# A change to a kernel

A Trainium2 kernel in Tile for eight cores. Each change is traced through the code before it is run; then its result is given, and at the end why.

## The inputs

From the reference program:

~~~python
kernel_name = 'mk_seq_postln_d1_jaxref_r8_d91f28'
~~~

The reference program's inputs, by name, type and shape, before any split over the cores:

~~~text
L0_attn_x: bfloat16 [8, 512, 256]
L0_attn_w_qkv: bfloat16 [256, 768]
L0_attn_w_out: bfloat16 [256, 256]
L0_ffn_gate_w: bfloat16 [16, 256]
L0_ffn_gate_b: bfloat16 [16]
L0_ffn_w1: bfloat16 [16, 176, 256]
L0_ffn_b1: bfloat16 [16, 176]
L0_ffn_w2: bfloat16 [16, 256, 176]
L0_ffn_b2: bfloat16 [16, 256]
L0_ffn_w3: bfloat16 [16, 176, 256]
L0_ffn_b3: bfloat16 [16, 176]
L0_ffn_ws1: bfloat16 [352, 256]
L0_ffn_bs1: bfloat16 [352]
L0_ffn_ws2: bfloat16 [256, 352]
L0_ffn_bs2: bfloat16 [256]
L0_ffn_ws3: bfloat16 [352, 256]
L0_ffn_bs3: bfloat16 [352]
~~~

## The kernel

This version passes the check below.

~~~python
import concourse.bass as bass
import concourse.tile as tile
from concourse import mybir
BF = mybir.dt.bfloat16
F32 = mybir.dt.float32
FH = mybir.dt.float16
AF = mybir.ActivationFunctionType
ALU = mybir.AluOpType
AX = mybir.AxisListType
NT = 25
def input_shard_spec():
    return {"L0_attn_x": (("core_a", "core_b", "hbm"), None, None)}
def kernel(tc, ins, outs):
    nc = tc.nc
    x2 = ins["L0_attn_x"][:, :, :].rearrange("a s d -> (a s) d")
    out = outs[0]
    PE, DVE, ACT, POOL, SP = nc.tensor, nc.vector, nc.scalar, nc.gpsimd, nc.sync
    with tc.sbuf_pool(name="const", bufs=1) as cp, tc.sbuf_pool(name="work", bufs=2) as wk, \
            tc.tile_pool(name="dr", bufs=1, space=bass.MemoryType.DRAM) as dp, \
            tc.psum_pool(name="ps", bufs=1) as ps:
        xT = cp.tile([128, 2, 512], BF, name="xT")
        wq = cp.tile([128, 2, 768], BF, name="wq")
        SP.dma_start_transpose(out=xT[:], in_=x2)
        wqd = ins["L0_attn_w_qkv"][:, :].rearrange("(k p) c -> p k c", p=128)
        ACT.dma_start(out=wq[:, :, 0:512], in_=wqd[:, :, 0:512])
        ACT.dma_start(out=wq[:, :, 512:768], in_=wqd[:, :, 512:768])
        wo = cp.tile([128, 2, 256], BF, name="wo")
        ACT.dma_start(out=wo[:], in_=ins["L0_attn_w_out"][:, :].rearrange("(k p) c -> p k c", p=128))
        bn = cp.tile([128, 128], BF, name="bn")
        b2a = cp.tile([17, 256], BF, name="b2a")
        gb = cp.tile([128, 16], BF, name="gb")
        gwT = cp.tile([128, 2, 16], BF, name="gwT")
        w1T = cp.tile([128, 2, 3168], BF, name="w1T")
        w3T = cp.tile([128, 2, 3168], BF, name="w3T")
        w2T = cp.tile([128, NT, 2, 128], BF, name="w2T")
        w2n = [cp.tile([128, 3200], BF, name=f"w2n{i}") for i in range(2)]
        wz = cp.tile([128, 512], BF, name="wz")
        DVE.memset(wz[:], 0.0)
        wh = cp.tile([128, 240], FH, name="wh")
        DVE.memset(wh[:], 0.0)
        DVE.memset(bn[:], 0.0)
        for dt in range(2):
            DVE.memset(w2n[dt][:, 3168:3200], 0.0)
        SP.dma_start_transpose(out=gwT[:], in_=ins["L0_ffn_gate_w"][:, :])
        SP.dma_start_transpose(out=w1T[:, :, 0:2816], in_=ins["L0_ffn_w1"][:, :, :].rearrange("e h d -> (e h) d"))
        SP.dma_start_transpose(out=w3T[:, :, 0:2816], in_=ins["L0_ffn_w3"][:, :, :].rearrange("e h d -> (e h) d"))
        SP.dma_start_transpose(out=w1T[:, :, 2816:3168], in_=ins["L0_ffn_ws1"][:, :])
        SP.dma_start_transpose(out=w3T[:, :, 2816:3168], in_=ins["L0_ffn_ws3"][:, :])
        for dt in range(2):
            ds = slice(dt * 128, dt * 128 + 128)
            SP.dma_start(out=w2n[dt][:, 2816:3168], in_=ins["L0_ffn_ws2"][ds, :])
            SP.dma_start(out=w2n[dt][:, 0:2816].rearrange("p (e h) -> p e h", e=16),
                         in_=ins["L0_ffn_w2"][:, ds, :].rearrange("e d h -> d e h"))
        for dt in range(2):
            SP.dma_start_transpose(out=w2T[:, :, dt, :], in_=w2n[dt][:])
        pm = cp.tile([128, 2], F32, name="pm")
        pz = cp.tile([128, 4], F32, name="pz")
        POOL.memset(pz[:], 1.0)
        POOL.affine_select(pz[:], pz[:], [[-32, 4]], ALU.is_ge, 0.0, base=0, channel_multiplier=1)
        POOL.affine_select(pz[:], pz[:], [[32, 4]], ALU.is_ge, 0.0, base=15, channel_multiplier=-1)
        POOL.tensor_tensor(pz[:, 0:2], pz[:, 0:2], pz[:, 2:4], op=ALU.add)
        POOL.tensor_tensor(pm[:, 0:1], pz[:, 0:1], pz[:, 1:2], op=ALU.add)
        POOL.tensor_scalar(pm[:, 1:2], pm[:, 0:1], -1.0, 1.0, op0=ALU.mult, op1=ALU.add)
        ident = cp.tile([128, 128], BF, name="ident")
        POOL.memset(ident[:], 1.0)
        POOL.affine_select(ident[:], ident[:], [[1, 128]], ALU.is_equal, 0.0, base=0, channel_multiplier=-1)
        warm = cp.tile([128, 1], F32, name="warm")
        ACT.activation(warm[:], wz[:, 0:1], AF.Exp)
        mhalf = cp.tile([128, 2], F32, name="mhalf")
        POOL.memset(mhalf[:], -0.5)
        for r0, bm, bs in ((0, "L0_ffn_b1", "L0_ffn_bs1"), (32, "L0_ffn_b3", "L0_ffn_bs3")):
            POOL.dma_start(out=bn[r0:r0 + 22, :], in_=ins[bm][:, :].flatten().rearrange("(t p) -> t p", p=128))
            POOL.dma_start(out=bn[r0 + 22:r0 + 24, :], in_=ins[bs][0:256].rearrange("(t p) -> t p", p=128))
            POOL.dma_start(out=bn[r0 + 24:r0 + 25, 0:96], in_=ins[bs][256:352].rearrange("(t p) -> t p", p=96))
        POOL.dma_start(out=gb[:], in_=ins["L0_ffn_gate_b"][:].partition_broadcast(128))
        POOL.dma_start(out=b2a[0:16, :], in_=ins["L0_ffn_b2"][:, :])
        POOL.dma_start(out=b2a[16:17, :], in_=ins["L0_ffn_bs2"][:].rearrange("(o d) -> o d", o=1))
        cmask = cp.tile([128, 128], BF, name="cmask")
        POOL.memset(cmask[:], 0.0)
        POOL.affine_select(cmask[:], cmask[:], [[-1, 128]], ALU.is_ge, -1e30, base=0, channel_multiplier=1)
        idh = cp.tile([128, 128], FH, name="idh")
        idf = cp.tile([128, 128], F32, name="idf")
        id2 = cp.tile([128, 2, 256], BF, name="id2")
        def identities():
            DVE.tensor_scalar(gwT[:], gwT[:], 0.5, None, op0=ALU.mult)
            DVE.memset(id2[:], 0.0)
            DVE.tensor_copy(idh[:], ident[:])
            DVE.tensor_copy(idf[:], ident[:])
            for k in range(2):
                DVE.tensor_copy(id2[:, k, k * 128:k * 128 + 128], ident[:])
        qT = [cp.tile([128, 2, 256], FH, name=f"qT{i}") for i in range(2)]
        kT = [[cp.tile([128, 2, 256], FH, name=f"kT{i}{par}") for i in range(2)] for par in range(2)]
        vaug = cp.tile([128, 4, 16, 17], FH, name="vaug")
        DVE.memset(vaug[:, :, :, 16:17], 1.0)
        chunks = [(0, 2), (2, 1), (3, 1)]
        NC = len(chunks)
        x1T = [cp.tile([128, 2, 128 * k], BF, name=f"x1T{c}") for c, (_, k) in enumerate(chunks)]
        cwT = [cp.tile([17, 128 * k], BF, name=f"cwT{c}") for c, (_, k) in enumerate(chunks)]
        cB = [cp.tile([128, 22, 128 * k], BF, name=f"cB{c}") for c, (_, k) in enumerate(chunks)]
        mine = [cp.tile([128, 256 * k + 2 * (c == 0)], BF, name=f"mine{c}") for c, (_, k) in enumerate(chunks)]
        every = [cp.tile([128, 8, 256 * k + 2 * (c == 0)], BF, name=f"every{c}") for c, (_, k) in enumerate(chunks)]
        bT = cp.tile([128, 64], F32, name="bT")
        ok = cp.tile([128, 4, 16], F32, name="ok")
        ones = cp.tile([128, 1], F32, name="ones")
        POOL.memset(ones[:], 1.0)
        bh = cp.tile([128, 32], F32, name="bh")
        def kk(hf):
            cs = slice(hf * 256, hf * 256 + 256)
            p = ps.tile([128, 2, 256], F32, name="pk", tag="m")
            for mt in range(2):
                for k in range(2):
                    PE.matmul(p[:, mt, :], lhsT=wq[:, k, 256 + mt * 128:256 + mt * 128 + 128], rhs=xT[:, k, cs],
                              start=(k == 0), stop=(k == 1))
            for par in range(2):
                DVE.tensor_scalar(kT[par][hf][:], p[:], pm[:, par:par + 1], None, op0=ALU.mult)
        def qq(hf):
            cs = slice(hf * 256, hf * 256 + 256)
            p = ps.tile([128, 2, 256], F32, name="pq", tag="h", bufs=2)
            for mt in range(2):
                for k in range(2):
                    PE.matmul(p[:, mt, :], lhsT=wq[:, k, mt * 128:mt * 128 + 128], rhs=xT[:, k, cs],
                              start=(k == 0), stop=(k == 1))
            if hf == 0:
                ACT.activation(qT[hf][:], p[:], AF.Copy)
            else:
                DVE.tensor_copy(qT[hf][:], p[:])
        def vv(hf):
            p = ps.tile([128, 2, 256], F32, name="qv", tag="h", bufs=2)
            for s in range(2):
                j = hf * 2 + s
                for k in range(2):
                    PE.matmul(p[:, s, :], lhsT=xT[:, k, j * 128:j * 128 + 128], rhs=wq[:, k, 512:768],
                              start=(k == 0), stop=(k == 1))
            DVE.tensor_copy(vaug[:, hf * 2:hf * 2 + 2, :, 0:16], p[:].rearrange("p s (h d) -> p s h d", d=16))
        def biases():
            bps = ps.tile([128, 64], BF, name="bps", tag="m")
            PE.transpose(bps[:], bn[0:64, :], ident[0:64, 0:64])
            DVE.tensor_copy(bT[:], bps[:])
            DVE.tensor_scalar(bh[:], bps[:, 0:32], 0.5, None, op0=ALU.mult)
        units = []
        for j in range(4):
            nh = (4, 2, 1, 1)[j]
            for a in range(4 // nh):
                for rp in (0, 2):
                    hs = [[8 * mt + 2 * r + par for mt in range(2) for par in range(2)][a * nh:a * nh + nh] for r in (rp, rp + 1)]
                    units.append((j, hs))
        def score(unit, sp):
            j, hs = unit
            w, nh = (j + 1) * 128, len(hs[0])
            st = sp.tile([128, 2, 512], F32, name="st", tag="st", bufs=2)
            for gi in range(nh):
                for i in range(j + 1):
                    for s in range(2):
                        h = hs[s][gi]
                        r = (h % 8) // 2
                        c = gi * w + i * 128
                        PE.matmul(st[:, s, c:c + 128], lhsT=kT[h % 2][i // 2][r * 32:r * 32 + 32, h // 8, (i % 2) * 128:(i % 2) * 128 + 128],
                                  rhs=qT[j // 2][r * 32:r * 32 + 32, h // 8, (j % 2) * 128:(j % 2) * 128 + 128], start=True, stop=True,
                                  tile_position=(r * 32, 0))
            pt = wk.tile([128, 2, 512], FH, name="pt", bufs=4)
            lexp[0] = ACT.activation(pt[:, :, 0:nh * w], st[:, :, 0:nh * w], AF.Exp, scale=0.25)
            dv = pt[:, :, 0:nh * w].rearrange("p s (g w) -> p s g w", g=nh)[:, :, :, j * 128:j * 128 + 128]
            lsel[0] = POOL.affine_select(dv, dv, [[0, 2], [0, nh], [1, 128]], ALU.is_ge, 0.0, base=0, channel_multiplier=-1)
            return pt
        def values(unit, pt, ob, warm, first):
            j, hs = unit
            for i in range(warm):
                PE.matmul(ob[:, 272:512], lhsT=pt[:, 0, 0:128], rhs=wh[:, 0:240], start=(first and i == 0), stop=True, skip_group_check=True)
            o = ob[:, 0:272].rearrange("p (h d) -> p h d", d=17)
            w = (j + 1) * 128
            for s in range(2):
                for gi, h in enumerate(hs[s]):
                    for i in range(j + 1):
                        c = gi * w + i * 128
                        PE.matmul(o[:, h, :], lhsT=pt[:, s, c:c + 128], rhs=vaug[:, i, h, :], start=(i == 0), stop=(i == j))
        def post(j, ob, check=True):
            o = ob[:, 0:272].rearrange("p (h d) -> p h d", d=17)
            if check:
                lo = wk.tile([128, 16], F32, name="lo")
                DVE.tensor_scalar(lo[:], o[:, :, 16], SUM_LO, None, op0=ALU.is_ge)
                DVE.scalar_tensor_tensor(ok[:, j, :], o[:, :, 16], SUM_HI, lo[:], op0=ALU.is_le, op1=ALU.mult)
                if j == 3:
                    okn = wk.tile([128, 1], F32, name="okn")
                    DVE.tensor_reduce(okn[:], ok[:].rearrange("p j h -> p (j h)"), axis=AX.X, op=ALU.add)
                    DVE.tensor_copy(mine[0][:, 512:514], okn[:].to_broadcast([128, 2]))
            rs = wk.tile([128, 16], F32, name="rs")
            DVE.reciprocal(rs[:], o[:, :, 16])
            att = wk.tile([128, 256], FH, name="att")
            DVE.tensor_tensor(att[:].rearrange("p (h d) -> p h d", d=16), o[:, :, 0:16],
                              rs[:].unsqueeze(2).to_broadcast([128, 16, 16]), op=ALU.mult)
            c = max(i for i in range(NC) if chunks[i][0] <= j)
            tt = j - chunks[c][0]
            pt_ = ("m", "h", "m", "m")[j]
            tsl = slice(j * 128, j * 128 + 128)
            csl = slice(tt * 128, tt * 128 + 128)
            ap_ = ps.tile([128, 2, 128], FH, name="ap_", tag=pt_, bufs=1 + (pt_ == "h"))
            for k in range(2):
                PE.transpose(ap_[:, k, :], att[:, k * 128:k * 128 + 128], idh[:])
            attT = wk.tile([128, 2, 128], FH, name="attT")
            DVE.tensor_copy(attT[:], ap_[:])
            r1 = ps.tile([128, 256], F32, name="r1", tag=pt_, bufs=1 + (pt_ == "h"))
            for k in range(2):
                PE.matmul(r1[:], lhsT=xT[:, k, tsl], rhs=id2[:, k, :], start=(k == 0), stop=False)
            for k in range(2):
                PE.matmul(r1[:], lhsT=attT[:, k, :], rhs=wo[:, k, :], start=False, stop=(k == 1))
            st6 = wk.tile([128, 6], F32, name="st6")
            mv = wk.tile([128, 2], F32, name="mv")
            DVE.bn_stats(st6[:], r1[:])
            DVE.bn_aggr(mv[:], st6[:])
            DVE.tensor_scalar(mv[:, 1:2], mv[:, 1:2], 1e-5, None, op0=ALU.add)
            POOL.tensor_tensor(mv[:, 1:2], mv[:, 1:2], mhalf[:, 0:1], op=ALU.pow)
            x1 = wk.tile([128, 256], F32, name="x1")
            DVE.tensor_scalar(x1[:], r1[:], mv[:, 0:1], mv[:, 1:2], op0=ALU.subtract, op1=ALU.mult)
            xp = ps.tile([128, 2, 128], F32, name="xp", tag=pt_, bufs=1 + (pt_ == "h"))
            for k in range(2):
                PE.transpose(xp[:, k, :], x1[:, k * 128:k * 128 + 128], idf[:])
            DVE.tensor_copy(x1T[c][:, :, csl], xp[:])
            xlo = wk.tile([128, 2, 128], BF, name="xlo")
            DVE.tensor_tensor(xlo[:], xp[:], x1T[c][:, :, csl], op=ALU.subtract)
            gs = ps.tile([128, 16], F32, name="gs", tag=pt_, bufs=1 + (pt_ == "h"))
            for k in range(2):
                PE.matmul(gs[:], lhsT=x1T[c][:, k, csl], rhs=gwT[:, k, :], start=(k == 0), stop=False)
            for k in range(2):
                PE.matmul(gs[:], lhsT=xlo[:, k, :], rhs=gwT[:, k, :], start=False, stop=(k == 1))
            gm = wk.tile([128, 1], F32, name="gm")
            DVE.tensor_reduce(gm[:], gs[:], axis=AX.X, op=ALU.max, negate=True)
            pr = wk.tile([128, 16], F32, name="pr")
            sm = wk.tile([128, 1], F32, name="sm")
            th = wk.tile([128, 16], F32, name="th")
            ACT.activation(th[:], gs[:], AF.Tanh, bias=gm[:])
            DVE.tensor_scalar(pr[:], th[:], -1.0, 1.0, op0=ALU.mult, op1=ALU.add)
            DVE.reciprocal(pr[:], pr[:])
            DVE.scalar_tensor_tensor(pr[:], th[:], 1.0, pr[:], op0=ALU.add, op1=ALU.mult, accum_out=sm[:])
            DVE.reciprocal(sm[:], sm[:])
            DVE.tensor_scalar(pr[:], pr[:], sm[:], None, op0=ALU.mult)
            bi = wk.tile([128, 16], F32, name="bi")
            DVE.tensor_tensor(bi[:], pr[:], gb[:], op=ALU.add)
            t8 = wk.tile([128, 8], F32, name="t8")
            DVE.max(out=t8[:], in_=bi[:])
            cw = wk.tile([128, 17], F32, name="cw")
            POOL.memset(cw[:, 16:17], 1.0)
            DVE.scalar_tensor_tensor(cw[:, 0:16], bi[:], t8[:, 5:6], pr[:], op0=ALU.is_ge, op1=ALU.mult)
            cps = ps.tile([17, 128], F32, name="cps", tag=pt_, bufs=1 + (pt_ == "h"))
            PE.transpose(cps[:], cw[:], idf[:])
            DVE.tensor_copy(cwT[c][:, tt * 128:tt * 128 + 128], cps[:])
            if tt == chunks[c][1] - 1:
                spread(c)
        def spread(c):
            W = 128 * chunks[c][1]
            cd = dp.tile([176, W], BF, name=f"cd{c}")
            SP.dma_start(out=cd[:].rearrange("(e m) s -> e m s", m=11),
                         in_=cwT[c][0:16, :].unsqueeze(1).to_broadcast([16, 11, W]))
            for q in range(8):
                SP.dma_start(out=cB[c][q * 16:q * 16 + 16, :, :],
                             in_=cd[:].rearrange("(t q) s -> q t s", q=8)[q].partition_broadcast(16))
        order = [22, 23, 24] + list(range(22))
        ybank = {}
        def up(c, n, h, tanh):
            t = order[n]
            M = 96 if t == 24 else 128
            W = 128 * chunks[c][1]
            for s, wT in ((0, w1T), (1, w3T)):
                for k in range(2):
                    PE.matmul(h[0:M, s, 0:W], lhsT=wT[:, k, t * 128:t * 128 + M], rhs=x1T[c][:, k, :],
                              start=(k == 0), stop=(k == 1))
            g = wk.tile([128, 256], BF, name="g", bufs=14)
            a = wk.tile([128, 256], BF, name="a", bufs=4)
            u = g if t >= 22 else wk.tile([128, 256], BF, name="u", bufs=14)
            if tanh:
                v = wk.tile([128, 256], BF, name="v", bufs=2)
                ACT.activation(a[0:M, 0:W], h[0:M, 0, 0:W], AF.Tanh, bias=bh[0:M, t:t + 1], scale=0.5)
                DVE.tensor_scalar(a[0:M, 0:W], a[0:M, 0:W], 0.5, 0.5, op0=ALU.mult, op1=ALU.add)
                DVE.scalar_tensor_tensor(v[0:M, 0:W], h[0:M, 0, 0:W], bT[0:M, t:t + 1], a[0:M, 0:W], op0=ALU.add, op1=ALU.mult)
                a = v
            else:
                i_act = ACT.activation(a[0:M, 0:W], h[0:M, 0, 0:W], AF.Silu, bias=bT[0:M, t:t + 1])
                if lexp[0] is not None:
                    tc.add_manual_dep(i_act.ins, lexp[0].ins.name, mybir.DependencyInfo(
                        mybir.DependencyClass.NoSync, mybir.DependencyReason.DATA), reason="act table")
                    lexp[0] = None
            DVE.scalar_tensor_tensor(u[0:M, 0:W], h[0:M, 1, 0:W], bT[0:M, 32 + t:33 + t], a[0:M, 0:W], op0=ALU.add, op1=ALU.mult)
            if t < 22:
                (POOL if c > 0 and n % 2 else DVE).tensor_tensor(g[:, 0:W], u[:, 0:W], cB[c][:, t, :], op=ALU.mult)
            return (c, n, t, M, g)
        def down(c, n, t, M, g):
            K = chunks[c][1]
            if n == 0:
                ybank[c] = (ypool[0] if c % 2 == 0 else ps).tile([128, 512], F32, name="y", tag="yo"[c % 2])
            y = ybank[c][:].rearrange("p (t d) -> p t d", t=2)
            if n == 0:
                for tt in range(K):
                    ts = slice(tt * 128, tt * 128 + 128)
                    PE.matmul(y[:, tt, :], lhsT=cwT[c][:, ts], rhs=b2a[:], start=(tt == 0), stop=False, skip_group_check=True)
                    for k in range(2):
                        PE.matmul(y[:, tt, :], lhsT=x1T[c][:, k, ts], rhs=id2[:, k, :], start=False, stop=False,
                                  skip_group_check=True)
            for tt in range(K):
                PE.matmul(y[:, tt, :], lhsT=g[0:M, tt * 128:tt * 128 + 128],
                          rhs=w2T[0:M, t, :, :].rearrange("p a b -> p (a b)"), start=False, stop=(n == NT - 1),
                          skip_group_check=True)
            if n < NT - 1:
                return
            mv = wk.tile([128, 2, 2], F32, name="mvb")
            for tt in range(K):
                st6 = wk.tile([128, 6], F32, name="st6b")
                DVE.bn_stats(st6[:], y[:, tt, :])
                DVE.bn_aggr(mv[:, tt, :], st6[:])
            DVE.tensor_scalar(mv[:, 0:K, 1], mv[:, 0:K, 1], 1e-5, None, op0=ALU.add)
            POOL.tensor_tensor(mv[:, 0:K, 1], mv[:, 0:K, 1], mhalf[:, 0:K], op=ALU.pow)
            for tt in range(K):
                DVE.tensor_scalar(mine[c][:, tt * 256:tt * 256 + 256], y[:, tt, :], mv[:, tt, 0:1], mv[:, tt, 1:2], op0=ALU.subtract, op1=ALU.mult)
        SUM_LO, SUM_HI = 2.0 ** -9, 60000.0
        grp = [list(range(8))]
        def attention_max(j, xp):
            o = ps.tile([128, 512], F32, name="o", tag="o")
            w = (j + 1) * 128
            for h in range(16):
                r, mt = (h % 8) // 2, h // 8
                sn = xp.tile([128, 512], F32, name="sn", tag="sn", bufs=2)
                for i in range(j + 1):
                    PE.matmul(sn[:, i * 128:i * 128 + 128], lhsT=qT[j // 2][r * 32:r * 32 + 32, mt, (j % 2) * 128:(j % 2) * 128 + 128],
                              rhs=kT[h % 2][i // 2][r * 32:r * 32 + 32, mt, (i % 2) * 128:(i % 2) * 128 + 128], start=True, stop=(i < j),
                              tile_position=(r * 32, 0))
                PE.matmul(sn[:, j * 128:w], lhsT=ident[:], rhs=cmask[:], start=False, stop=True)
                nm = wk.tile([128, 1], F32, name="nm")
                DVE.tensor_reduce(nm[:], sn[:, 0:w], axis=AX.X, op=ALU.max, negate=True)
                DVE.tensor_scalar(nm[:], nm[:], 0.25, None, op0=ALU.mult)
                pt = wk.tile([128, 2, 512], FH, name="pt", bufs=4)
                ACT.activation(pt[:, 0, 0:w], sn[:, 0:w], AF.Exp, scale=0.25, bias=nm[:])
                tp = xp.tile([128, 512], FH, name="tp", tag="tp")
                for i in range(j + 1):
                    PE.transpose(tp[:, i * 128:i * 128 + 128], pt[:, 0, i * 128:i * 128 + 128], idh[:])
                DVE.tensor_copy(pt[:, 1, 0:w], tp[:, 0:w])
                for i in range(j + 1):
                    PE.matmul(o[:, h * 17:h * 17 + 17], lhsT=pt[:, 1, i * 128:i * 128 + 128], rhs=vaug[:, i, h, :],
                              start=(i == 0), stop=(i == j))
            return o
        def redo_with_max():
            with tc.psum_pool(name="xp", bufs=1) as xp:
                for j in range(4):
                    post(j, attention_max(j, xp), check=False)
                lexp[0] = None
                ypool[0] = xp
                for c in range(NC):
                    for n in range(NT):
                        down(*up(c, n, ps.tile([128, 2, 256], F32, name="h", tag="h", bufs=2), False))
                    send(c)
        def send(c):
            with tc.collective(replica_groups=grp, shared_outs=[every[c][:]], sems=1) as cc:
                (recv,) = cc.sems
                inc = cc.remote_dma_broadcast_einops(every[c][:], mine[c][:], remote_sem=recv,
                                                     repeat="R p f -> S p R f")
                cc.wait_inc(recv, inc, acquire=[every[c][:]])
            t0, K = chunks[c]
            for tt in range(K):
                for e, r in ((SP, 0), (ACT if c == NC - 1 else SP, 4)):
                    e.dma_start(out=out[r:r + 4, (t0 + tt) * 128:(t0 + tt) * 128 + 128, :].rearrange("r p d -> p r d"),
                                in_=every[c][:, r:r + 4, tt * 256:tt * 256 + 256])
        lsel, lexp, ypool = [None], [None], [None]
        pend, o, gq = [], None, []
        todo = [(c, n) for c in range(NC) for n in range(NT)]
        UP0, TANH, WARM, POSTP = 14, 8, 2, 200
        def flush(warm=0):
            nonlocal o
            unit, pt = pend.pop(0)
            first = o is None
            if first:
                o = ps.tile([128, 512], F32, name="o", tag="o")
            values(unit, pt, o, warm, first)
            if not pend or pend[0][0][0] != unit[0]:
                with tc.high_priority(offset=POSTP):
                    post(unit[0], o)
                o = None
        sp_order = tc.manual_schedule(engines={mybir.EngineType.SP})
        sp_order.__enter__()
        with tc.psum_pool(name="sp", bufs=1) as sp:
            with tc.manual_schedule(engines={mybir.EngineType.PE, mybir.EngineType.DVE}):
                wp = ps.tile([128, 512], F32, name="wp", tag="o")
                for _ in range(7):
                    PE.matmul(wp[:], lhsT=wz[:, 0:128], rhs=wz[:], start=True, stop=True)
                kk(0)
                qq(0)
                vv(0)
                for n in range(2):
                    pend.append((units[n], score(units[n], sp)))
                kk(1)
                qq(1)
                pend.append((units[2], score(units[2], sp)))
                flush(WARM)
                vv(1)
            identities()
            for n, unit in enumerate(units):
                if n < 3:
                    continue
                pend.append((unit, score(unit, sp)))
                if n == 6:
                    biases()
                if len(pend) > 2:
                    flush(WARM if n < UP0 else 0)
                if n >= UP0 and n - UP0 < TANH:
                    c, m = todo.pop(0)
                    gq.append(up(c, m, ps.tile([128, 2, 256], F32, name="h", tag="h", bufs=2), True))
        while pend:
            flush()
        tc.hold_ready_signals(grp, lsel[0].ins)
        with tc.psum_pool(name="hp", bufs=1) as hp:
            i = 0
            ypool[0] = hp
            while todo:
                c, m = todo.pop(0)
                if i % 5 < 3:
                    h = hp.tile([128, 2, 256], F32, name="h2", tag="h2", bufs=3)
                else:
                    h = ps.tile([128, 2, 256], F32, name="h", tag="h", bufs=2)
                gq.append(up(c, m, h, c == 0 and m < TANH))
                i += 1
                for _ in range(2):
                    if len(gq) > 3:
                        q = gq.pop(0)
                        down(*q)
                        if q[1] == NT - 1:
                            send(q[0])
            for q in gq:
                down(*q)
            send(NC - 1)
            nok = wk.tile([128, 1], F32, name="nok")
            DVE.tensor_reduce(nok[:], every[0][:, :, 512], axis=AX.X, op=ALU.add)
            tot = ps.tile([1, 1], F32, name="tot", tag="m")
            PE.matmul(tot[:], lhsT=nok[:], rhs=ones[:], start=True, stop=True)
            toti = cp.tile([1, 1], mybir.dt.int32, name="toti")
            DVE.tensor_copy(toti[:], tot[:])
        good = nc.values_load(toti[0:1, 0:1], min_val=0, max_val=65536)
        with tc.If(good < 65536):
            redo_with_max()
        sp_order.__exit__(None, None, None)
~~~

## The check

Each version is built for the chip and then run in the instruction-level simulator with its race detector on. The run must end, and the outputs must be finite and agree with the reference within bounds. A version can fail by a data race, a semaphore race, a deadlock, NaN or inf, wrong values, a read of memory that it has not written, or a refusal by the build. The simulator fills memory that was never written with NaN and refuses most reads of bytes that still belong to an earlier tile. Tile gives a tile its slot at its first write; tiles of one tag take their slots in the order in which the code first writes them, while other ready work may be reordered; a deadlock over slots is found when the kernel is built.

## Change 1, to the kernel above

~~~diff
--- before.py
+++ after.py
@@ -158,7 +158,7 @@
                                   rhs=qT[j // 2][r * 32:r * 32 + 32, h // 8, (j % 2) * 128:(j % 2) * 128 + 128], start=True, stop=True,
                                   tile_position=(r * 32, 0))
             pt = wk.tile([128, 2, 512], FH, name="pt", bufs=4)
-            lexp[0] = ACT.activation(pt[:, :, 0:nh * w], st[:, :, 0:nh * w], AF.Exp, scale=0.25)
+            ACT.activation(pt[:, :, 0:nh * w], st[:, :, 0:nh * w], AF.Exp, scale=0.25)
             dv = pt[:, :, 0:nh * w].rearrange("p s (g w) -> p s g w", g=nh)[:, :, :, j * 128:j * 128 + 128]
             lsel[0] = POOL.affine_select(dv, dv, [[0, 2], [0, nh], [1, 128]], ALU.is_ge, 0.0, base=0, channel_multiplier=-1)
             return pt
@@ -188,6 +188,7 @@
             att = wk.tile([128, 256], FH, name="att")
             DVE.tensor_tensor(att[:].rearrange("p (h d) -> p h d", d=16), o[:, :, 0:16],
                               rs[:].unsqueeze(2).to_broadcast([128, 16, 16]), op=ALU.mult)
+            yield
             c = max(i for i in range(NC) if chunks[i][0] <= j)
             tt = j - chunks[c][0]
             pt_ = ("m", "h", "m", "m")[j]
@@ -198,6 +199,7 @@
                 PE.transpose(ap_[:, k, :], att[:, k * 128:k * 128 + 128], idh[:])
             attT = wk.tile([128, 2, 128], FH, name="attT")
             DVE.tensor_copy(attT[:], ap_[:])
+            yield
             r1 = ps.tile([128, 256], F32, name="r1", tag=pt_, bufs=1 + (pt_ == "h"))
             for k in range(2):
                 PE.matmul(r1[:], lhsT=xT[:, k, tsl], rhs=id2[:, k, :], start=(k == 0), stop=False)
@@ -209,14 +211,18 @@
             DVE.bn_aggr(mv[:], st6[:])
             DVE.tensor_scalar(mv[:, 1:2], mv[:, 1:2], 1e-5, None, op0=ALU.add)
             POOL.tensor_tensor(mv[:, 1:2], mv[:, 1:2], mhalf[:, 0:1], op=ALU.pow)
+            yield
+            yield
             x1 = wk.tile([128, 256], F32, name="x1")
             DVE.tensor_scalar(x1[:], r1[:], mv[:, 0:1], mv[:, 1:2], op0=ALU.subtract, op1=ALU.mult)
+            yield
             xp = ps.tile([128, 2, 128], F32, name="xp", tag=pt_, bufs=1 + (pt_ == "h"))
             for k in range(2):
                 PE.transpose(xp[:, k, :], x1[:, k * 128:k * 128 + 128], idf[:])
             DVE.tensor_copy(x1T[c][:, :, csl], xp[:])
             xlo = wk.tile([128, 2, 128], BF, name="xlo")
             DVE.tensor_tensor(xlo[:], xp[:], x1T[c][:, :, csl], op=ALU.subtract)
+            yield
             gs = ps.tile([128, 16], F32, name="gs", tag=pt_, bufs=1 + (pt_ == "h"))
             for k in range(2):
                 PE.matmul(gs[:], lhsT=x1T[c][:, k, csl], rhs=gwT[:, k, :], start=(k == 0), stop=False)
@@ -228,6 +234,8 @@
             sm = wk.tile([128, 1], F32, name="sm")
             th = wk.tile([128, 16], F32, name="th")
             ACT.activation(th[:], gs[:], AF.Tanh, bias=gm[:])
+            yield
+            yield
             DVE.tensor_scalar(pr[:], th[:], -1.0, 1.0, op0=ALU.mult, op1=ALU.add)
             DVE.reciprocal(pr[:], pr[:])
             DVE.scalar_tensor_tensor(pr[:], th[:], 1.0, pr[:], op0=ALU.add, op1=ALU.mult, accum_out=sm[:])
@@ -240,6 +248,7 @@
             cw = wk.tile([128, 17], F32, name="cw")
             POOL.memset(cw[:, 16:17], 1.0)
             DVE.scalar_tensor_tensor(cw[:, 0:16], bi[:], t8[:, 5:6], pr[:], op0=ALU.is_ge, op1=ALU.mult)
+            yield
             cps = ps.tile([17, 128], F32, name="cps", tag=pt_, bufs=1 + (pt_ == "h"))
             PE.transpose(cps[:], cw[:], idf[:])
             DVE.tensor_copy(cwT[c][:, tt * 128:tt * 128 + 128], cps[:])
@@ -263,24 +272,26 @@
                 for k in range(2):
                     PE.matmul(h[0:M, s, 0:W], lhsT=wT[:, k, t * 128:t * 128 + M], rhs=x1T[c][:, k, :],
                               start=(k == 0), stop=(k == 1))
-            g = wk.tile([128, 256], BF, name="g", bufs=14)
             a = wk.tile([128, 256], BF, name="a", bufs=4)
-            u = g if t >= 22 else wk.tile([128, 256], BF, name="u", bufs=14)
+            if tanh:
+                ACT.activation(a[0:M, 0:W], h[0:M, 0, 0:W], AF.Tanh, bias=bh[0:M, t:t + 1], scale=0.5)
+            else:
+                ACT.activation(a[0:M, 0:W], h[0:M, 0, 0:W], AF.Silu, bias=bT[0:M, t:t + 1])
+            return (c, n, t, M, W, h, a, tanh)
+        def gate(c, n, t, M, W, h, a, tanh):
             if tanh:
                 v = wk.tile([128, 256], BF, name="v", bufs=2)
-                ACT.activation(a[0:M, 0:W], h[0:M, 0, 0:W], AF.Tanh, bias=bh[0:M, t:t + 1], scale=0.5)
                 DVE.tensor_scalar(a[0:M, 0:W], a[0:M, 0:W], 0.5, 0.5, op0=ALU.mult, op1=ALU.add)
                 DVE.scalar_tensor_tensor(v[0:M, 0:W], h[0:M, 0, 0:W], bT[0:M, t:t + 1], a[0:M, 0:W], op0=ALU.add, op1=ALU.mult)
                 a = v
-            else:
-                i_act = ACT.activation(a[0:M, 0:W], h[0:M, 0, 0:W], AF.Silu, bias=bT[0:M, t:t + 1])
-                if lexp[0] is not None:
-                    tc.add_manual_dep(i_act.ins, lexp[0].ins.name, mybir.DependencyInfo(
-                        mybir.DependencyClass.NoSync, mybir.DependencyReason.DATA), reason="act table")
-                    lexp[0] = None
+            u = wk.tile([128, 256], BF, name="u", bufs=26)
             DVE.scalar_tensor_tensor(u[0:M, 0:W], h[0:M, 1, 0:W], bT[0:M, 32 + t:33 + t], a[0:M, 0:W], op0=ALU.add, op1=ALU.mult)
-            if t < 22:
-                (POOL if c > 0 and n % 2 else DVE).tensor_tensor(g[:, 0:W], u[:, 0:W], cB[c][:, t, :], op=ALU.mult)
+            return (c, n, t, M, W, u)
+        def route(c, n, t, M, W, u):
+            if t >= 22:
+                return (c, n, t, M, u)
+            g = wk.tile([128, 256], BF, name="g", bufs=8)
+            (POOL if c > 0 and n % 2 else DVE).tensor_tensor(g[:, 0:W], u[:, 0:W], cB[c][:, t, :], op=ALU.mult)
             return (c, n, t, M, g)
         def down(c, n, t, M, g):
             K = chunks[c][1]
@@ -298,8 +309,9 @@
                 PE.matmul(y[:, tt, :], lhsT=g[0:M, tt * 128:tt * 128 + 128],
                           rhs=w2T[0:M, t, :, :].rearrange("p a b -> p (a b)"), start=False, stop=(n == NT - 1),
                           skip_group_check=True)
-            if n < NT - 1:
-                return
+        def finish(c):
+            K = chunks[c][1]
+            y = ybank[c][:].rearrange("p (t d) -> p t d", t=2)
             mv = wk.tile([128, 2, 2], F32, name="mvb")
             for tt in range(K):
                 st6 = wk.tile([128, 6], F32, name="st6b")
@@ -307,8 +319,11 @@
                 DVE.bn_aggr(mv[:, tt, :], st6[:])
             DVE.tensor_scalar(mv[:, 0:K, 1], mv[:, 0:K, 1], 1e-5, None, op0=ALU.add)
             POOL.tensor_tensor(mv[:, 0:K, 1], mv[:, 0:K, 1], mhalf[:, 0:K], op=ALU.pow)
+            yield
+            yield
             for tt in range(K):
                 DVE.tensor_scalar(mine[c][:, tt * 256:tt * 256 + 256], y[:, tt, :], mv[:, tt, 0:1], mv[:, tt, 1:2], op0=ALU.subtract, op1=ALU.mult)
+            send(c)
         SUM_LO, SUM_HI = 2.0 ** -9, 60000.0
         grp = [list(range(8))]
         def attention_max(j, xp):
@@ -338,13 +353,14 @@
         def redo_with_max():
             with tc.psum_pool(name="xp", bufs=1) as xp:
                 for j in range(4):
-                    post(j, attention_max(j, xp), check=False)
-                lexp[0] = None
+                    for _ in post(j, attention_max(j, xp), check=False):
+                        pass
                 ypool[0] = xp
                 for c in range(NC):
                     for n in range(NT):
-                        down(*up(c, n, ps.tile([128, 2, 256], F32, name="h", tag="h", bufs=2), False))
-                    send(c)
+                        down(*route(*gate(*up(c, n, ps.tile([128, 2, 256], F32, name="h", tag="h", bufs=2), False))))
+                    for _ in finish(c):
+                        pass
         def send(c):
             with tc.collective(replica_groups=grp, shared_outs=[every[c][:]], sems=1) as cc:
                 (recv,) = cc.sems
@@ -356,10 +372,16 @@
                 for e, r in ((SP, 0), (ACT if c == NC - 1 else SP, 4)):
                     e.dma_start(out=out[r:r + 4, (t0 + tt) * 128:(t0 + tt) * 128 + 128, :].rearrange("r p d -> p r d"),
                                 in_=every[c][:, r:r + 4, tt * 256:tt * 256 + 256])
-        lsel, lexp, ypool = [None], [None], [None]
-        pend, o, gq = [], None, []
+        lsel, ypool = [None], [None]
+        pend, o, live = [], None, []
         todo = [(c, n) for c in range(NC) for n in range(NT)]
-        UP0, TANH, WARM, POSTP = 14, 8, 2, 200
+        UP0, WARM, D0 = 14, 3, 12
+        toGate, toRoute, toDown = [], [], []
+        EN = mybir.EngineType
+        def pump():
+            for g in list(live):
+                if next(g, 0) == 0:
+                    live.remove(g)
         def flush(warm=0):
             nonlocal o
             unit, pt = pend.pop(0)
@@ -368,61 +390,69 @@
                 o = ps.tile([128, 512], F32, name="o", tag="o")
             values(unit, pt, o, warm, first)
             if not pend or pend[0][0][0] != unit[0]:
-                with tc.high_priority(offset=POSTP):
-                    post(unit[0], o)
+                live.append(post(unit[0], o))
                 o = None
-        sp_order = tc.manual_schedule(engines={mybir.EngineType.SP})
+        def do_down():
+            q = toDown.pop(0)
+            down(*q)
+            if q[1] == NT - 1:
+                live.append(finish(q[0]))
+        sp_order = tc.manual_schedule(engines={EN.SP, EN.PE, EN.DVE, EN.Activation})
         sp_order.__enter__()
         with tc.psum_pool(name="sp", bufs=1) as sp:
-            with tc.manual_schedule(engines={mybir.EngineType.PE, mybir.EngineType.DVE}):
-                wp = ps.tile([128, 512], F32, name="wp", tag="o")
-                for _ in range(7):
-                    PE.matmul(wp[:], lhsT=wz[:, 0:128], rhs=wz[:], start=True, stop=True)
-                kk(0)
-                qq(0)
-                vv(0)
-                for n in range(2):
-                    pend.append((units[n], score(units[n], sp)))
-                kk(1)
-                qq(1)
-                pend.append((units[2], score(units[2], sp)))
-                flush(WARM)
-                vv(1)
-            identities()
-            for n, unit in enumerate(units):
-                if n < 3:
-                    continue
-                pend.append((unit, score(unit, sp)))
+            wp = ps.tile([128, 512], F32, name="wp", tag="o")
+            for _ in range(7):
+                PE.matmul(wp[:], lhsT=wz[:, 0:128], rhs=wz[:], start=True, stop=True)
+            kk(0)
+            qq(0)
+            vv(0)
+            for n in range(2):
+                pend.append((units[n], score(units[n], sp)))
+            kk(1)
+            qq(1)
+            vv(1)
+            for n in range(2, len(units)):
+                pump()
+                if toGate:
+                    toRoute.append(gate(*toGate.pop(0)))
+                pend.append((units[n], score(units[n], sp)))
+                flush(WARM if n < UP0 else 0)
+                if n == 3:
+                    identities()
                 if n == 6:
                     biases()
-                if len(pend) > 2:
-                    flush(WARM if n < UP0 else 0)
-                if n >= UP0 and n - UP0 < TANH:
+                if n >= UP0:
                     c, m = todo.pop(0)
-                    gq.append(up(c, m, ps.tile([128, 2, 256], F32, name="h", tag="h", bufs=2), True))
+                    toGate.append(up(c, m, ps.tile([128, 2, 256], F32, name="h", tag="h", bufs=2), True))
         while pend:
             flush()
         tc.hold_ready_signals(grp, lsel[0].ins)
         with tc.psum_pool(name="hp", bufs=1) as hp:
-            i = 0
             ypool[0] = hp
-            while todo:
-                c, m = todo.pop(0)
-                if i % 5 < 3:
-                    h = hp.tile([128, 2, 256], F32, name="h2", tag="h2", bufs=3)
+            k = 0
+            while todo or toRoute or toDown or live:
+                pump()
+                while toGate:
+                    toRoute.append(gate(*toGate.pop(0)))
+                if todo:
+                    c, m = todo.pop(0)
+                    if k % 5 < 3:
+                        h = hp.tile([128, 2, 256], F32, name="h2", tag="h2", bufs=3)
+                    else:
+                        h = ps.tile([128, 2, 256], F32, name="h", tag="h", bufs=2)
+                    ctx = up(c, m, h, False)
+                    new = gate(*ctx)
                 else:
-                    h = ps.tile([128, 2, 256], F32, name="h", tag="h", bufs=2)
-                gq.append(up(c, m, h, c == 0 and m < TANH))
-                i += 1
-                for _ in range(2):
-                    if len(gq) > 3:
-                        q = gq.pop(0)
-                        down(*q)
-                        if q[1] == NT - 1:
-                            send(q[0])
-            for q in gq:
-                down(*q)
-            send(NC - 1)
+                    new = None
+                if k >= D0 or not todo:
+                    for _ in range(3):
+                        if toRoute:
+                            toDown.append(route(*toRoute.pop(0)))
+                        if len(toDown) > 2 or not todo and toDown:
+                            do_down()
+                if new:
+                    toRoute.append(new)
+                k += 1
             nok = wk.tile([128, 1], F32, name="nok")
             DVE.tensor_reduce(nok[:], every[0][:, :, 512], axis=AX.X, op=ALU.add)
             tot = ps.tile([1, 1], F32, name="tot", tag="m")
~~~

### Trace

1. The hunks in order.
   - `score`: drops the `lexp[0] =` binding.
   - `post`: becomes a generator with ten `yield`s. It touches PSUM tags "m" (j = 0, 2, 3) and "h" (j = 1).
   - `up`: split into `up`, `gate` and `route`. `u` gets 26 buffers, `g` 8, and the act-table dependency is dropped.
   - `down`: loses its tail to the generator `finish`, which calls `send`.
   - `redo_with_max`: drains the generators at once.
   - Driver state: `live`, `toGate`, `toRoute`, `toDown`, `pump`. `flush` now appends a generator instead of running `post`.
   - `sp_order`: the manual schedule now covers SP, PE, DVE and Activation for the whole body.
   - Score loop: starts at n = 2, flushes every trip, `biases()` stays at n == 6.
   - `hp` loop: rewritten around `pump`, `gate`, `route` and `do_down`.

2. Generator protocol. `next(g, 0) == 0` is false for a bare `yield`, which gives None, and true on exhaustion. The list is copied while iterating. A body starts at its first pump, not at `live.append`. This is sound.

3. Segments of `post`, one per pump:
   - S0: check, `rs`, `att`.
   - S1: `ap_`, `attT`.
   - S2: `r1`, statistics, the POOL pow.
   - S3: empty.
   - S4: `x1`, read from `r1`.
   - S5: `xp`, `x1T`, `xlo`.
   - S6: `gs` up to the Tanh.
   - S7: empty.
   - S8: `pr` through `cw`.
   - S9: `cps`, `cwT`, `spread`.

   The only PSUM tile that stays live across a yield is `r1`. It is written in S2 and last read in S4 by `DVE.tensor_scalar(x1[:], r1[:], ...)`.

4. When each `post` begins. `nh = (4, 2, 1, 1)[j]` gives 2, 4, 8 and 8 units, so indices 0-1, 2-5, 6-13 and 14-21. Trip n flushes unit n-2. At n = 2 unit 0 leaves and `pend[0]` is unit 1, still j = 0, so nothing is appended. At n = 3 unit 1 leaves and `pend[0]` is unit 2, j = 1, so post(0) is appended. Post(1) is appended at n = 7, post(2) at n = 15, and post(3) in the tail `while pend`.

5. Tag "o", one buffer: does the new `o` at n = 4 overtake S0's reads? `pump()` at n = 4 emits post(0)'s S0, with every read of the old `o`, before the `flush` of the same trip writes the new one. In program order PE waits for DVE instructions that need nothing later. Closed. The same holds at n = 8 and n = 16.

6. Do the `idh` and `idf` reads find written data? `identities()` runs at n = 3; the first `idh` read is S1 at n = 5, and `idf` is read first in S5 at n = 9. Closed.

7. Tag "m", one buffer, first trips. `pk` from `kk` is read by its own two DVE instructions. Post(0) then runs S0 at n = 4, S1 at n = 5 and S2 at n = 6. S1 writes `ap_` and reads it into `attT` within one segment, which releases it. At n = 6 S2 writes `r1`, with `pt_` = "m" and `bufs=1`. Its last reader, S4, is emitted at n = 8.

8. Does anything else take tag "m" between n = 6 and n = 8? Trip n = 6 continues after the pump with the score, the flush and then `if n == 6: biases()`. That function has `bps = ps.tile([128, 64], BF, name="bps", tag="m")` and `PE.transpose(bps[:], ...)`. This is the same pool and the same tag, with one slot. `bps` is therefore first written after `r1` and must take `r1`'s slot.

9. Who frees it? `r1` is released after the `x1` instruction of trip 8 on DVE. Trip 6 emits `DVE.tensor_copy(bT[:], bps[:])` and the `bh` instruction on DVE, ahead of that `x1`. `EN.DVE` and `EN.PE` are in `sp_order`, entered before the `sp` pool and left at the end, so the written order binds both queues. The Trainium skill states that VectorE's queue is strict FIFO, so `x1` cannot pass the waiting copy in hardware either. The cycle is: `bps` transpose waits for `x1`; `x1` stands behind the `bT` copy; the copy waits for the `bps` transpose.

10. Could the scheduler escape by placing `bps` first? The slot is given at first write, in code order within one tag, and PE's order is fixed with the four `r1` matmuls ahead. `biases()` takes its one new tile, `bps`, from no other pool, and the pool default of one buffer applies to it. Before the change `post(0)` ran through to `cps` in one call, so no `r1` was open when `biases()` was written. Now it is. The cycle does not depend on timing.

11. The "h" tag for post(1), two buffers. S0 runs at n = 8, S2 at n = 10, S4 at n = 12, S9 at n = 17. `up` tiles begin at n = 14. At n = 17 the `h` of trip 16 is still open when `cps` is written, since `gate` follows the pump, but the second slot is free because trip 15's tile was gated at n = 16. Closed.

12. Post(2) against post(3) on "m". Post(2) gets S0 to S5 at n = 16 to 21. In the `hp` loop, k = 0 gives post(2) S6 and post(3) S0. At k = 2 post(3) runs S2 and opens `r1`, and at k = 3 `pump` runs post(2)'s S9 first, whose `cps` also has tag "m". Post(3)'s `x1` comes at k = 4, behind the DVE copy `cwT[c]...` of `cps`. This is a second cycle of the same kind.

13. Remaining places. `u` grows by 12 x 512 B and `g` shrinks by 6 x 512 B, a net 3 KiB, so no sum is needed. PSUM: `ps` holds m, h x 2 and o for 4 banks, plus `st` at two banks x 2, which makes 8. `hp` holds `h2` x 3 and `y`, again 4. Operands of `gate` and `route` keep their engines, and POOL reads only SBUF `u` and `cB`.

14. Weighing. The slot cycle of step 9 is certain in the fixed program order, and step 12 gives a second. No race, value or space fault comes ahead of it. The expectation is that the version fails by a deadlock over the one "m" slot between `r1` of post(0) and `bps`, found when the kernel is built.

Verdict before the run: it deadlocks (chance of passing: 3 in 100).

### Result

The version deadlocked.

~~~text
concourse.bass_interp.DeadlockException: Deadlock detected!
Tile cw_1018 (needed by I-1019, InstMemset from kernel.py::249) is waiting for a slot of tag 'cw' (without tag= or offset=, a tile's tag is its name) of pool 'work' (bufs=2); all of that tag's slots are held by cw_571, cw_698.
Tile bps_418 (needed by I-419, InstMatmult from kernel.py::137) is waiting for a slot of tag 'm' of pool 'ps' (bufs=1); all of that tag's slots are held by r1_386.
If the tiles on a line above must be live at the same time, raise bufs= for their tag or give some of them another tag.
Core 0, ins I-420, InstTensorCopy from kernel.py::138 deadlocked waiting for instruction I-419, InstMatmult from kernel.py::137 to complete in instruction I-420
Core 0, ins I-421, InstTensorScalarPtr from kernel.py::139 deadlocked waiting for instruction I-420, InstTensorCopy from kernel.py::138 to start in instruction I-421
Core 0, ins I-423, InstMatmult from kernel.py::157 deadlocked waiting for instruction I-419, InstMatmult from kernel.py::137 to start in instruction I-423
Core 0, ins I-424, InstMatmult from kernel.py::157 deadlocked waiting for instruction I-423, InstMatmult from kernel.py::157 to start in instruction I-424
Core 0, ins I-425, InstMatmult from kernel.py::157 deadlocked waiting for instruction I-423, InstMatmult from kernel.py::157 to start in instruction I-425
Core 0, ins I-427, InstMatmult from kernel.py::157 deadlocked waiting for instruction I-425, InstMatmult from concourse/k
~~~

## Trying a fix

Steps 8 and 9 found it: `bps_418` waits for the only slot of tag 'm', held by `r1_386`. `cw_1018` only follows: the 'cw' slots await stalled transposes. Step 12's second cycle lies hidden behind it, so `biases()` moves past `x1`, and post(3) needs another tag.

~~~diff
--- before.py
+++ after.py
@@ -192,5 +192,5 @@
             c = max(i for i in range(NC) if chunks[i][0] <= j)
             tt = j - chunks[c][0]
-            pt_ = ("m", "h", "m", "m")[j]
+            pt_ = ("m", "h", "m", "h")[j]
             tsl = slice(j * 128, j * 128 + 128)
             csl = slice(tt * 128, tt * 128 + 128)
@@ -420,5 +420,5 @@
                 if n == 3:
                     identities()
-                if n == 6:
+                if n == 8:
                     biases()
                 if n >= UP0:
~~~

At n = 8 the pump has emitted `x1` before `bps`; the first user of `bh` is at n = 14. Post(3) on "h" holds `r1` from k = 2 to 4, while each `h` of k = 3 and 4 is gated in its own trip, so two slots suffice. No bank is added, and at most 21 `u` tiles are live against 26. An unseen fault in the collectives or in unordered Pool work remains possible; passing is likely. Chance of passing: 85 in 100.

The patched version passed the check.

The run confirms the two hunks together; neither was tested alone, the build never reported step 12's cycle, and the patched version was not run on a chip. The patch cures the fault: the order of a one-slot tag no longer runs against the engine order. It gives up two trips of lead for the biases, and post(3) now shares the "h" slots with `up`. By the code, `n == 5` would also place `biases()` outside the life of `r1`.

## Why change 1 failed

The rule, from the code and the message: with one buffer, the old tile's last reader must run before the next tile's first write, so under a fixed PE and DVE order that reader must neither need, nor stand in its queue behind, an instruction that waits for that write. Here `x1` stands behind the `bT` copy; writing the last reader before the new tile is a simple way to keep the rule. Before the change `post` ran whole within one `flush`, so no `r1` was open in code order at `biases()`. The same rule covers two live generators: a segment of one must not open a one-slot tag and queue that tile's reader ahead of the last reader of the tile that the other still holds, as step 12 shows.

On a chip. The build stops while the instructions are being ordered, so no program exists and nothing reaches a chip.

The trace in hindsight. The trace's verdict was right, and steps 8 and 9 decided it. Step 1 is false in "a generator with ten `yield`s": one after `att`, one after `attT`, two after the pow, one after `x1`, one after `xlo`, two after the Tanh and one after `cw` make nine, giving the ten segments that step 3 lists correctly. The result settles step 10's question: no other order freed `bps`. Step 12's second cycle was not reached in the failing run; recounted, it stands in the failing code, and the patched version does not have it, since post(3) then uses "h".

To carry over. When a routine becomes a generator whose pieces are interleaved under a fixed engine order, list each PSUM tile that stays live across a `yield` and check every other first write under its tag, including one-off helpers and a second live generator, against the piece that holds its last reader.
